# A change to a kernel

A Trainium2 kernel in Tile for eight cores. Each change is traced through the code before it is run; then its result is given, and at the end why.

## The reference

~~~python
import numpy as np
import jax
import jax.numpy as jnp
def _softmax(x, axis=-1):
    return jax.nn.softmax(x, axis=axis)
def _gelu(x):
    return jax.nn.gelu(x, approximate=True)
def _silu(x):
    return jax.nn.silu(x)
def _sigmoid(x):
    return jax.nn.sigmoid(x)
def _layernorm(x, axis=-1, eps=1e-05):
    m = jnp.mean(x, axis=axis, keepdims=True)
    v = jnp.var(x, axis=axis, keepdims=True)
    return (x - m) / jnp.sqrt(v + eps)
def _scatter_add(tgt, idx, src, axis=0):
    return tgt.at[idx].add(src)
def _segment_sum(src, seg, n):
    return jax.ops.segment_sum(src, seg, n)
kernel_name = 'mk_conv_preact_d1_conv_nhwc512_r2_c3d0ce'
def setup_float32(seed: int=0):
    np.random.seed(seed)
    _w = jnp.asarray
    def _rec_inputs():
        import jax
        import jax.numpy as jnp
        _gk = jax.random.key(0)
        x = -0.0003957 + 1 * jax.random.normal(jax.random.fold_in(_gk, 1), (8, 56, 56, 256), jnp.float32)
        return x
    x = _rec_inputs()
    def _L0_conv_setup():
        import jax, jax.numpy as jnp
        import numpy as np
        DIM = 256
        HEADS = 8
        HEAD_DIM = DIM // HEADS
        N_WIN = 7
        TOPK = 4
        SCALE = DIM ** (-0.5)
        def _grid2seq(t, rs):
            B, C, H, W = t.shape
            rh, rw = (H // rs[0], W // rs[1])
            t = t.reshape(B, HEADS, HEAD_DIM, rh, rs[0], rw, rs[1])
            t = t.transpose(0, 1, 3, 5, 4, 6, 2)
            return (t.reshape(B, HEADS, rh * rw, rs[0] * rs[1], HEAD_DIM), rh, rw)
        def _seq2grid(t, rh, rw, rs):
            B, m, nreg, _, d = t.shape
            t = t.reshape(B, m, rh, rw, rs[0], rs[1], d)
            t = t.transpose(0, 1, 6, 2, 4, 3, 5)
            return t.reshape(B, m * d, rh * rs[0], rw * rs[1])
        key = jax.random.key(0)
        ks = jax.random.split(key, 7)
        B, H, W = (8, 56, 56)
        x = jax.random.normal(ks[0], (B, H, W, DIM), dtype=jnp.float32)
        qkv_w = jax.random.normal(ks[1], (3 * DIM, DIM), dtype=jnp.float32) * DIM ** (-0.5)
        qkv_b = jnp.zeros((3 * DIM,), dtype=jnp.float32)
        lepe_w = jax.random.normal(ks[2], (DIM, 1, 3, 3), dtype=jnp.float32) * 0.1
        lepe_b = jnp.zeros((DIM,), dtype=jnp.float32)
        out_w = jax.random.normal(ks[3], (DIM, DIM), dtype=jnp.float32) * DIM ** (-0.5)
        out_b = jnp.zeros((DIM,), dtype=jnp.float32)
        return {'x': x, 'qkv_w': qkv_w, 'qkv_b': qkv_b, 'lepe_w': lepe_w, 'lepe_b': lepe_b, 'out_w': out_w, 'out_b': out_b}
    _L0_conv_all = _L0_conv_setup()
    _L0_conv_in = {k: v for k, v in _L0_conv_all.items() if k in ('qkv_w', 'qkv_b', 'lepe_w', 'lepe_b', 'out_w', 'out_b')}
    del _L0_conv_all
    return {'x': x, 'L0_conv_qkv_w': _L0_conv_in['qkv_w'], 'L0_conv_qkv_b': _L0_conv_in['qkv_b'], 'L0_conv_lepe_w': _L0_conv_in['lepe_w'], 'L0_conv_lepe_b': _L0_conv_in['lepe_b'], 'L0_conv_out_w': _L0_conv_in['out_w'], 'L0_conv_out_b': _L0_conv_in['out_b']}
def reference_float32(x, L0_conv_qkv_w, L0_conv_qkv_b, L0_conv_lepe_w, L0_conv_lepe_b, L0_conv_out_w, L0_conv_out_b):
    import jax
    import jax.numpy as jnp
    def _L0_conv_ref(x, qkv_w, qkv_b, lepe_w, lepe_b, out_w, out_b):
        import jax, jax.numpy as jnp
        import numpy as np
        DIM = 256
        HEADS = 8
        HEAD_DIM = DIM // HEADS
        N_WIN = 7
        TOPK = 4
        SCALE = DIM ** (-0.5)
        def _grid2seq(t, rs):
            B, C, H, W = t.shape
            rh, rw = (H // rs[0], W // rs[1])
            t = t.reshape(B, HEADS, HEAD_DIM, rh, rs[0], rw, rs[1])
            t = t.transpose(0, 1, 3, 5, 4, 6, 2)
            return (t.reshape(B, HEADS, rh * rw, rs[0] * rs[1], HEAD_DIM), rh, rw)
        def _seq2grid(t, rh, rw, rs):
            B, m, nreg, _, d = t.shape
            t = t.reshape(B, m, rh, rw, rs[0], rs[1], d)
            t = t.transpose(0, 1, 6, 2, 4, 3, 5)
            return t.reshape(B, m * d, rh * rs[0], rw * rs[1])
        xc = x.transpose(0, 3, 1, 2)
        N, C, H, W = xc.shape
        rs = (H // N_WIN, W // N_WIN)
        qkv = jnp.einsum('nchw,oc->nohw', xc, qkv_w) + qkv_b[None, :, None, None]
        q, k, v = jnp.split(qkv, 3, axis=1)
        def pool(t):
            t = t.reshape(N, C, N_WIN, rs[0], N_WIN, rs[1])
            return t.mean(axis=(3, 5))
        q_r = jax.lax.stop_gradient(pool(q)).transpose(0, 2, 3, 1).reshape(N, N_WIN * N_WIN, C)
        k_r = jax.lax.stop_gradient(pool(k)).reshape(N, C, N_WIN * N_WIN)
        a_r = q_r @ k_r
        _, idx_r = jax.lax.top_k(a_r, TOPK)
        idx_r = jnp.broadcast_to(idx_r[:, None], (N, HEADS, N_WIN * N_WIN, TOPK))
        qs, rh, rw = _grid2seq(q, rs)
        ks_, _, _ = _grid2seq(k, rs)
        vs, _, _ = _grid2seq(v, rs)
        bsz, nh, kv_nreg, kv_rsz, hd = ks_.shape
        q_nreg = qs.shape[2]
        idx = idx_r[:, :, :, :, None, None]
        key_g = jnp.take_along_axis(ks_[:, :, None], idx, axis=3)
        val_g = jnp.take_along_axis(vs[:, :, None], idx, axis=3)
        key_g = key_g.reshape(bsz, nh, q_nreg, TOPK * kv_rsz, hd)
        val_g = val_g.reshape(bsz, nh, q_nreg, TOPK * kv_rsz, hd)
        attn = jnp.einsum('bhnqd,bhnkd->bhnqk', qs * SCALE, key_g)
        attn = jax.nn.softmax(attn, axis=-1)
        out = jnp.einsum('bhnqk,bhnkd->bhnqd', attn, val_g)
        out = _seq2grid(out, rh, rw, rs)
        lepe = jax.lax.conv_general_dilated(v, lepe_w, window_strides=(1, 1), padding='SAME', feature_group_count=DIM, dimension_numbers=('NCHW', 'OIHW', 'NCHW'))
        lepe = lepe + lepe_b[None, :, None, None]
        out = out + lepe
        out = jnp.einsum('nchw,oc->nohw', out, out_w) + out_b[None, :, None, None]
        return out.transpose(0, 2, 3, 1)
    def _gn(v, G=32, eps=1e-05):
        B_, H_, W_, C_ = v.shape
        g = v.reshape(B_, H_, W_, G, C_ // G)
        m = jnp.mean(g, axis=(1, 2, 4), keepdims=True)
        s = jnp.var(g, axis=(1, 2, 4), keepdims=True)
        return ((g - m) / jnp.sqrt(s + eps)).reshape(v.shape)
    def _ln_c(v, eps=1e-06):
        m = jnp.mean(v, axis=-1, keepdims=True)
        s = jnp.var(v, axis=-1, keepdims=True)
        return (v - m) / jnp.sqrt(s + eps)
    def _ln_t(v, eps=1e-05):
        m = jnp.mean(v, axis=-1, keepdims=True)
        s = jnp.var(v, axis=-1, keepdims=True)
        return (v - m) / jnp.sqrt(s + eps)
    def _to_tokens(v):
        B_, H_, W_, C_ = v.shape
        return v.reshape(B_, H_ * W_, C_)
    def _from_tokens(t, like):
        return t.reshape(like.shape)
    x = x + _L0_conv_ref(_gn(x), L0_conv_qkv_w, L0_conv_qkv_b, L0_conv_lepe_w, L0_conv_lepe_b, L0_conv_out_w, L0_conv_out_b)
    return x
_drawn_inputs = setup_float32
def setup_float32(seed=0):
    import zlib
    import numpy as np
    out = dict(_drawn_inputs(seed))
    spreads = {'L0_conv_qkv_b': (0.0, 0.1), 'L0_conv_lepe_b': (0.0, 0.1), 'L0_conv_out_b': (0.0, 0.1)}
    factors = {}
    for name, (base, spread) in spreads.items():
        noise = np.random.default_rng([zlib.crc32(name.encode()), seed]).standard_normal(out[name].shape)
        drawn = base * np.exp(spread * noise) if base else spread * noise
        out[name] = jnp.asarray(drawn.astype(out[name].dtype))
    for name, factor in factors.items():
        out[name] = (out[name] * factor).astype(out[name].dtype)
    return out
def setup_inputs():
    return {k: jnp.asarray(v).astype(jnp.bfloat16) for k, v in setup_float32(0).items()}
def reference(**inputs):
    out = reference_float32(**{k: v.astype(jnp.float32) for k, v in inputs.items()})
    return jax.tree.map(lambda v: v.astype(jnp.bfloat16), out)
~~~

## The kernel

This version passes the check below. Parts that the changes do not touch are left out, as marked.

~~~python
from contextlib import ExitStack
import numpy as np
import ml_dtypes
import concourse.bass as bass
from concourse import mybir
from concourse.libnrt import PhysicalAddress, logical_to_physical_core_id, get_dma_mask_from_physical
bf = mybir.dt.bfloat16
f32 = mybir.dt.float32
i32 = mybir.dt.int32
u32 = mybir.dt.uint32
ET = mybir.EngineType
AF = mybir.ActivationFunctionType
ALU = mybir.AluOpType
AX = mybir.AxisListType
REC = 386
def input_shard_spec():
    return {"x": (("core_a", "core_b", "hbm"), None, None, None)}
def kernel(tc, ins, outs):
    nc = tc.nc
    PE, V, A, G, SP = nc.tensor, nc.vector, nc.scalar, nc.gpsimd, nc.sync
    x = ins["x"]
    qkv_w, qkv_b = ins["L0_conv_qkv_w"], ins["L0_conv_qkv_b"]
    lepe_w, lepe_b = ins["L0_conv_lepe_w"], ins["L0_conv_lepe_b"]
    out_w, out_b = ins["L0_conv_out_w"], ins["L0_conv_out_b"]
    out = outs[0]
    outf = out[:, :, :, :].rearrange("b h w c -> b (h w) c")
    cb = np.zeros((128, 128 + 8 + 128 + 32), np.float32)
    for c in range(96):
        cb[c, 264 + c % 32] = 1.0
    cb[:, :128] = np.eye(128)
    for p in range(112):
        cb[p, 128 + (p % 14) // 2] = 1.0 / 64
    cb[:, 136:264] = 1.0
    cf = np.zeros((128, 258), np.float32)
    for p in range(128):
        cf[p, (p // 8) * 8:(p // 8) * 8 + 8] = 1.0 / 392
    cf[:, 128:256] = np.eye(128)
    for p in range(128):
        cf[p, 256 + (p // 32) % 2] = 1.0
    cb_d = nc.inline_tensor(cb.astype(ml_dtypes.bfloat16), name="cb_const")
    cf_d = nc.inline_tensor(cf, name="cf_const")
    with tc.sbuf_pool(name="sb", bufs=1) as p, tc.tile_pool(name="dr", bufs=1, space=bass.MemoryType.DRAM) as dp, ExitStack() as es:
        pro = es.enter_context(ExitStack())
        pp0 = pro.enter_context(tc.psum_pool(name="ps0", bufs=1))
        banks = [pp0.tile([128, 512], f32, name=f"B{i}")[:] for i in range(8)]
        S, O, M = [], [], []
        VD = dp.tile([2, 128, 3364], bf, name="VD")
        cbt = p.tile([128, 296], bf, name="cbt")
        cft = p.tile([128, 258], f32, name="cft")
        x_sb = [p.tile([112, 4, 256], bf, name=f"x{s}") for s in range(7)]
        w_sb = p.tile([128, 6, 256], bf, name="w_sb")
        NXL = 5
        XL = [p.tile([128, 2, 4, 580], bf, name=f"XL{i}") for i in range(NXL)]
        XA = XL[0][:].rearrange("p e g x -> p (e g x)")
        WT = XA[:, 0:1536].rearrange("p (h c) -> p h c", h=2)
        wo_sb = XA[:, 1536:2048].rearrange("p (k c) -> p k c", k=2)
        brow = XA[0:1, 2048:3328]
        iexp = XA[0:49, 3328:3524].rearrange("p (r k) -> p r k", k=4)
        lwx = p.tile([96, 8, 3], bf, name="lwx")
        NDR = 4
        R = [dp.tile([8, 448, 256], bf, name=f"R{s}") if s < NDR else p.tile([112, 7, 1024], bf, name=f"R{s}") for s in range(7)]
        R2 = [dp.tile([8, 448, 256], bf, name=f"R2{s}") for s in range(7)]
        bad_me = p.tile([16, 16], f32, name="bad_me")
        bad_all = p.tile([16, 8, 16], f32, name="bad_all")
        xf = x[:, :, :, :].rearrange("b h w c -> (b h w) c")
        A.dma_start(out=cbt[:], in_=cb_d[:, :])
        A.dma_start(out=brow[0:1, 1024:1280], in_=out_b[:].unsqueeze(0))
        for s in range(7):
            SP.dma_start(out=x_sb[s][:], in_=xf[448 * s:448 * s + 448, :].rearrange("(p t) c -> p t c", t=4))
        SP.dma_start(out=w_sb[:], in_=qkv_w[:, :].rearrange("(k p) c -> p k c", p=128))
        SP.dma_start(out=cft[:], in_=cf_d[:, :])
        SP.dma_start(out=wo_sb, in_=out_w[:, :].rearrange("(k p) c -> p k c", p=128))
        SP.dma_start(out=brow[0:1, 0:256], in_=qkv_b[0:256].unsqueeze(0))
        for e in range(2):
            SP.dma_start(out=brow[0:1, 512 + 128 * e:640 + 128 * e].rearrange("o (k d) -> o k d", d=32),
                         in_=qkv_b[512:768].unsqueeze(0).rearrange("o (k e d) -> o e k d", k=4, e=2)[:, e])
            SP.dma_start(out=brow[0:1, 768 + 128 * e:896 + 128 * e].rearrange("o (k d) -> o k d", d=32),
                         in_=lepe_b[:].unsqueeze(0).rearrange("o (k e d) -> o e k d", k=4, e=2)[:, e])
        lwn = p.tile([32, 8, 9], bf, name="lwn")
        SP.dma_start(out=lwn[:], in_=lepe_w[:, :, :, :].rearrange("(k c) o a b -> c k (o a b)", c=32))
        I = cbt[:, 0:128]
        ones = cbt[:, 136:264]
        A.preload_act_table_set("natural_log_exp_and_others")
        with tc.collective(replica_groups=[list(range(8))], shared_outs=[r[:] for r in R + R2] + [bad_all[:]], sems=9) as cc, tc.manual_schedule():
            mm = PE.matmul
            xT = [p.tile([128, 2, 448], bf, name=f"xT{s}") for s in range(7)]
            KV = p.tile([128, 49, REC], bf, name="KV")
            VTs = [p.tile([128, 2, 8, 58], bf, name=f"VTs{i}") for i in range(2)]
            VTs += [XL[4][:].rearrange("p e g x -> p (e g x)")[:, 928 * i:928 * i + 928].rearrange("p (e r w) -> p e r w", e=2, r=8)
                    for i in range(5)]
            for i in range(7):
# ... lines 92 to 96 left out
            WoT = p.tile([128, 2, 256], bf, name="WoT")
            WTs = p.tile([128, 2, 768], bf, name="WTs")
            ob_b = p.tile([128, 256], bf, name="ob_b")
            wz = p.tile([128, 512], bf, name="wz")
            V.memset(wz[:], 0.0)
            def warm(n, b):
                for _ in range(n):
                    mm((banks[b] if isinstance(b, int) else b)[:, 0:512], wz[:, 0:128], wz[:], start=True, stop=True)
            def wt_part(h):
                bk = [banks[5], banks[2]] if h == 0 else [banks[3], banks[0]]
                for k in range(6):
                    b = bk[0][:, k * 128:k * 128 + 128] if k < 4 else bk[1][:, (k - 4) * 128:(k - 4) * 128 + 128]
                    mm(b, w_sb[:, k, h * 128:h * 128 + 128], I, start=True, stop=True)
                A.copy(WT[:, h, 0:512], bk[0][:, 0:512])
                A.copy(WT[:, h, 512:768].rearrange("p (e k d) -> p e k d", e=2, k=4),
                       bk[1][:, 0:256].rearrange("p (k e d) -> p e k d", k=4, e=2))
            epst = p.tile([128, 1], f32, name="epst")
            G.memset(epst[:], 1e-5)
            dgl = p.tile([96, 24, 32], bf, name="dgl")
            wop = w_sb[:, 0:2, :].rearrange("p a c -> p (a c)").rearrange("p (k e c) -> p k e c", k=2, e=2)
            def add_bias(s):
                G.tensor_tensor(x_sb[s][:], x_sb[s][:], ob_b[0:112, :].unsqueeze(1).to_broadcast([112, 4, 256]), ALU.add)
            warm(8, 4)
            NST, NPT = 6, 4
            stg = [p.tile([128, 4, REC], bf, name=f"stg{i}") for i in range(NST)]
            XS = stg[5][:].rearrange("p k c -> p (k c)")
# ... lines 123 to 125 left out
            sums = p.tile([128, 7], f32, name="sums")
            PT = [p.tile([128, 1024], bf, name=f"PT{i}") for i in range(NPT)]
            junk = PT[0][:, 0:448]
            st = p.tile([128, 4], f32, name="st")
            pbank = banks[7]
            for s in range(7):
                for h in range(2):
                    tb = banks[(2 * s + h) % 4]
                    tv = tb[:, 0:448].rearrange("p (r i k t) -> p t i r k", r=7, i=8, k=2, t=4)
                    for t in range(4):
                        lh = x_sb[s][:, t, h * 128:h * 128 + 128]
                        mm(tv[:, t], lh, I[0:112, 0:112], start=True, stop=True)
                        mm(pbank[:, h * 49 + s * 7:h * 49 + s * 7 + 7], lh, cbt[0:112, 128:135],
                           start=(t == 0), stop=(t == 3))
                        if h == 1:
                            mm(banks[4][:, 0:128], lh, lh, start=(s == 0 and t == 0), stop=(s == 6 and t == 3))
                    A.copy(xT[s][:, h, :], tb[:, 0:448])
                    if h == 0 and s < 6:
                        V.scalar_tensor_tensor(junk, xT[s][:, h, :], 1.0, xT[s][:, h, :], ALU.mult, ALU.mult,
                                               accum_out=sums[:, s:s + 1])
                if s == 0:
                    mm(banks[5][:, 0:256], ones[0:1, :], brow[0:1, 1024:1280], start=True, stop=True)
                    A.copy(ob_b[:], banks[5][:, 0:256])
                add_bias(s)
            for h in range(2):
                wt_part(h)
            for k in range(2):
                for e in range(2):
# ... lines 154 to 171 left out
            mean = p.tile([128, 2], f32, name="mean")
            var = p.tile([128, 2], f32, name="var")
            rstd = p.tile([128, 2], f32, name="rstd")
# ... lines 175 to 184 left out
            bcol = p.tile([128, 6], f32, name="bcol")
# ... lines 186 to 192 left out
            mhl = p.tile([128, 2, 2], bf, name="mhl")
# ... lines 194 to 196 left out
            load = {"A": 0.0, "V": 1500.0}
            def on_act(cols):
                ca, cv = (61 + cols) / 1.2, (65 + cols) / 0.96
                if load["A"] + ca <= load["V"] + cv:
                    load["A"] += ca
                    return True
                load["V"] += cv
                return False
            nb, nbank = [0], [5]
            def bank():
                b = banks[nb[0] % nbank[0]]
                nb[0] += 1
                return b
            def kproj(s):
                for f in range(2):
                    b = bank()
                    for h in range(2):
                        mm(b[:, 0:448], WTs[:, h, 256 + f * 128:384 + f * 128], xT[s][:, h, :], start=(h == 0), stop=(h == 1))
                    for e in range(2):
                        o = KV[:, s * 7:s * 7 + 7, f * 128 + e * 64:f * 128 + e * 64 + 64]
                        i = b[:, 0:448].rearrange("p (r q) -> p r q", q=64)
                        if on_act(448):
                            A.activation(o, i, AF.Copy, scale=cft[:, 256 + e:257 + e])
                        else:
                            V.tensor_scalar(o, i, cft[:, 256 + e:257 + e], None, ALU.mult)
            def vproj(r0):
                n = min(4, 49 - r0)
                b = bank()
# ... lines 225 to 259 left out
            ar = p.tile([49, 49], f32, name="ar")
            mx = p.tile([49, 8], f32, name="mx")
            mi = p.tile([49, 8], u32, name="mi")
            mib = p.tile([49, 4], bf, name="mib")
            ix = p.tile([1, 196], i32, name="ix")
# ... lines 265 to 275 left out
            beff = p.tile([128, 4], f32, name="beff")
            bL = p.tile([128, 2], f32, name="bL")
            bt = p.tile([128, 4], f32, name="bt")
# ... lines 279 to 281 left out
            Q = [p.tile([128, 2, 448], bf, name=f"Q{i}") for i in range(2)]
            On = [p.tile([128, 4, 2, 128], bf, name=f"On{i}") for i in range(2)]
            OL = [p.tile([128, 2, 448], bf, name=f"OL{i}") for i in range(2)]
            rc = p.tile([128, 49, 4], f32, name="rc")
# ... lines 286 to 290 left out
            okc = p.tile([128, 1], f32, name="okc")
            okb = p.tile([128, 1], bf, name="okb")
            bad = p.tile([1, 1], i32, name="bad")
            badf = p.tile([1, 1], f32, name="badf")
            rmax = p.tile([128, 2], f32, name="rmax")
            def gather(n, to=None, share=True):
                s, j = divmod(n, 7)
                to = stg[n % NST] if to is None else to
# ... lines 299 to 310 left out
                        V.tensor_copy(to[:, k, :].bitcast(f32), KV32[:, bass.ds(regs["V"][4 * n + k], REC // 2)])
                for k in range(nv, 4):
                    v = regs[s][j * 4 + k]
                    G.tensor_copy(to[:, k, :].bitcast(f32), KV32[:, bass.ds(v, REC // 2)])
            def scores(n):
                s, j = divmod(n, 7)
                t, st_ = S[n % 2], stg[n % NST]
                for k in range(4):
                    for f in range(2):
                        for b in range(2):
                            mm(t[:, b, f * 256 + k * 64:f * 256 + k * 64 + 64],
                               st_[64 * b:64 * b + 64, k, f * 128:f * 128 + 128],
                               Q[s % 2][64 * b:64 * b + 64, f, j * 64:j * 64 + 64], start=True, stop=True,
                               tile_position=(64 * b, 0))
            def expo(n):
                A.activation(PT[n % NPT][:].rearrange("p (k b q) -> p b k q", b=2, q=64),
                             S[n % 2][:].rearrange("p b (k q) -> p b k q", q=64), AF.Exp, scale=0.0625)
            def av(n, pt=None, sg=None):
                pt, sg = PT[n % NPT] if pt is None else pt, stg[n % NST] if sg is None else sg
                c = n % 2 * 132
                for f in range(2):
                    for k in range(4):
                        for e in range(2):
                            mm(O[0][:, e, c + f * 65:c + f * 65 + 65],
                               pt[64 * e:64 * e + 64, (f * 4 + k) * 128:(f * 4 + k) * 128 + 128],
                               sg[64 * e:64 * e + 64, k, 256 + f * 64:321 + f * 64],
                               start=(k == 0), stop=(k == 3), tile_position=(64 * e, 0))
            def norm(n, m):
                c = n % 2
                V.reciprocal(rc[:, n:n + m, :].rearrange("p r (e f) -> p r e f", e=2),
                             O[0][:, :, 0:264].rearrange("p e (r x) -> p r e x", r=2)[:, c:c + m, :, 64:66])
                for n in range(n, n + m):
                    s, j = divmod(n, 7)
                    q, rp = divmod(j, 2)
                    Ov = O[0][:, :, n % 2 * 132:n % 2 * 132 + 132].rearrange("p e (f x) -> p e f x", f=2)
                    r_ = rc[:, n, :].rearrange("p (e f) -> p e f", e=2)
                    for b in range(2):
                        P_ = slice(64 * b, 64 * b + 64)
                        V.tensor_tensor(On[s % 2][64 * rp:64 * rp + 64, q].rearrange("p e (f b d) -> p e f b d", f=2, b=2)[:, :, :, b],
                                        Ov[P_, :, :, 32 * b:32 * b + 32], r_[P_].unsqueeze(3).to_broadcast([64, 2, 2, 32]), ALU.mult)
# ... lines 351 to 354 left out
            spare = []
            def mbank():
                if spare:
                    return spare.pop(0)
                if not M:
                    return bank()
                mi_[0] += 1
                return M[mi_[0] % 2]
            def qproj(s, f, fin=None):
                b = mbank()
                for h in range(2):
                    mm(b[:, 0:448], WTs[:, h, f * 128:f * 128 + 128], xT[s][:, h, :], start=(h == 0), stop=(h == 1))
                if s > 1 and f == 0 or s < 1 and on_act(448):
                    A.activation(Q[s % 2][:, f, :], b[:, 0:448], AF.Identity, bias=beff[:, f:f + 1])
                else:
                    V.tensor_scalar(Q[s % 2][:, f, :], b[:, 0:448], beff[:, f:f + 1], None, ALU.add)
            def vt(s, es=(0, 1)):
                bs = {e: mbank() for e in es}
                for j in range(7):
# ... lines 374 to 391 left out
            Lb = {}
            def shift(s):
                for dx in range(3):
                    SP.dma_start(out=XL[s % NXL][32 * dx:32 * dx + 32, :, :, 0:578].rearrange("p e g x -> p (e g) x"),
                                 in_=VD[:, :, 464 * s + dx:464 * s + dx + 578].rearrange("e (g c) x -> c (e g) x", c=32))
            def lepe(s, e):
                Lb[s, e] = mbank()
                for a in range(3):
                    for g in range(4):
                        mm(Lb[s, e][32 * g:32 * g + 32, 0:448].rearrange("p (i w) -> p i w", i=8),
                           dgl[:, (2 * g + e) * 3 + a, :],
                           XL[s % NXL][0:96, e, g, :].rearrange("p (r w) -> p r w", w=58)[:, a:a + 8, 0:56],
                           start=(a == 0), stop=(a == 2), tile_position=(0, 32 * g))
            def ot(s, e):
                L = Lb[s, e]
                for q in range(4):
                    if q < 3:
                        o = L[:, 0:448].rearrange("p (i r j) -> p r i j", i=8, r=7)[:, 2 * q:2 * q + 2]
                        mm(o, On[s % 2][:, q, e, :], I, start=False, stop=True, skip_group_check=True)
                    else:
                        o = L[:, 0:448].rearrange("p (i r j) -> p r i j", i=8, r=7)[:, 6]
                        mm(o, On[s % 2][:, q, e, :], I[:, 0:64], start=False, stop=True, skip_group_check=True)
                if s == 6 and e == 0:
                    A.activation(OL[s % 2][:, e, :], L[:, 0:448], AF.Identity, bias=bL[:, e:e + 1])
                else:
                    V.tensor_scalar(OL[s % 2][:, e, :], L[:, 0:448], bL[:, e:e + 1], None, ALU.add)
            Pb = {}
            def proj(s, t):
                if t % 2 == 0:
                    Pb[s] = mbank()
                b = Pb[s]
                for e in range(2):
                    mm(b[0:112, (t % 2) * 256:(t % 2) * 256 + 256],
                       OL[s % 2][:, e, :].rearrange("p (w t) -> p t w", t=4)[:, t], WoT[:, e, :], start=(e == 0),
                       stop=(e == 1 and not (s == 6 and t > 1)))
                if s == 6 and t > 1:
                    mm(b[0:112, (t % 2) * 256:(t % 2) * 256 + 256], I[0:112, 0:112], x_sb[s][:, t, :], start=False, stop=True)
                if s == 6 and t == 3:
                    A.copy(x_sb[s][:, 2:4, :], b[0:112, 0:512].rearrange("p (t c) -> p t c", t=2))
                elif t % 2 == 1:
                    V.tensor_tensor(x_sb[s][:, t - 1:t + 1, :], b[0:112, 0:512].rearrange("p (t c) -> p t c", t=2),
                                    x_sb[s][:, t - 1:t + 1, :], ALU.add)
            def send(s, R, sem):
                for arm in tc.SwitchCoreId([ET.Pool], n=128):
                    rank = arm.logical % 8
                    dst = logical_to_physical_core_id(arm.logical - rank, arm.node_id_4, trn_type="TRN2")
                    mask = get_dma_mask_from_physical(arm.pa.phys, dst)
                    pa = PhysicalAddress.from_phys(dst, node_id=arm.node_id_4)
                    if rank != 0:
                        cc.remote_dma(R[s][rank].rearrange("(p t) c -> p t c", t=4) if sem == 8 or s < NDR else
                                      R[s][:, rank - 1].rearrange("p (t c) -> p t c", t=4), x_sb[s][:], remote_sem=cc.sems[sem],
                                      pid=pa.pnc, routing_id=pa.rid, dma_engine_mask=mask)
                    elif sem == 0:
                        cc.wait_entry_barrier(synchronizes=[r[:] for r in R])
            def store(s, R, sem):
                for arm in tc.SwitchCoreId([ET.SP, ET.Pool], n=128):
                    if arm.logical % 8:
                        continue
                    dst = logical_to_physical_core_id(arm.logical, arm.node_id_4, trn_type="TRN2")
                    n = 0
                    for r in range(1, 8):
                        ph = logical_to_physical_core_id(arm.logical + r, arm.node_id_4, trn_type="TRN2")
                        n += bin(get_dma_mask_from_physical(ph, dst)).count("1")
                    own(s)
                    if sem == 8 and s < 6:
                        continue
                    if sem == 8:
                        n *= 7
                    for z in range(7) if sem == 8 else [s]:
                        if z == (0 if sem == 8 else s):
                            cc.wait_inc(cc.sems[sem], n, acquire=[r[:] for r in R] if sem == 8 else [R[s][:]])
                        for r in range(1, 8):
                            if sem == 8 or s < NDR:
                                SP.dma_start(out=outf[r, 448 * z:448 * z + 448, :], in_=R[z][r])
                            else:
                                SP.dma_start(out=outf[r, 448 * z:448 * z + 448, :].rearrange("(p t) c -> p (t c)", t=4),
                                             in_=R[z][:, r - 1])
            def all_ordinary():
                z = rc[:].rearrange("p n k -> p (n k)")
                V.tensor_scalar(okj, z, 1e-30, 1e30, ALU.max, ALU.min)
                V.scalar_tensor_tensor(okj, okj, 1.0, z, ALU.mult, ALU.not_equal, accum_out=okc[:])
                V.tensor_copy(okb[:], okc[:])
                b = mbank()
                mm(b[:, 0:1], ones, okb[:], start=True, stop=True)
                V.tensor_scalar(bad_me[:], b[0:16, 0:1].to_broadcast([16, 16]), 0.5, None, ALU.is_gt)
                n = cc.remote_dma_broadcast_einops(bad_all[:], bad_me[:], remote_sem=cc.sems[7], repeat="R p f -> S p R f")
                cc.wait_inc(cc.sems[7], n, acquire=[bad_all[:]])
                V.reduce_sum(badf[:], bad_all[0:1].rearrange("p r f -> p (r f)"), axis=AX.X)
                V.tensor_copy(bad[:], badf[:])
            def again():
                sg, pq, pt = stg[0], PT[0], PT[1]
                for s in range(7):
                    SP.dma_start(out=x_sb[s][:], in_=xf[448 * s:448 * s + 448, :].rearrange("(p t) c -> p t c", t=4))
                    add_bias(s)
                    shift(s)
                    for f in range(2):
                        qproj(s, f)
                    for m in range(7 * s, 7 * s + 7):
                        j = m % 7
                        gather(m, sg, False)
                        for f in range(2):
                            b = mbank()
                            for k in range(4):
                                for h in range(2):
                                    mm(b[64 * h:64 * h + 64, k * 128:k * 128 + 128], Q[s % 2][64 * h:64 * h + 64, f, j * 64:j * 64 + 64],
                                       sg[64 * h:64 * h + 64, k, f * 128:f * 128 + 128], start=True, stop=True,
                                       tile_position=(64 * h, 64 * h))
                            bv = b[:, 0:512].rearrange("p (k e q) -> p e k q", e=2, q=64)
                            V.tensor_reduce(rmax[:], bv, op=ALU.max, axis=AX.XY)
                            V.tensor_scalar(rmax[:], rmax[:], -0.0625, None, ALU.mult)
                            for e in range(2):
                                A.activation(pq[:, f * 512:f * 512 + 512].rearrange("p (k e q) -> p e k q", e=2, q=64)[:, e], bv[:, e],
                                             AF.Exp, scale=0.0625, bias=rmax[:, e:e + 1])
                            b = mbank()
                            for k in range(4):
                                mm(b[:, k * 128:k * 128 + 128], pq[:, f * 512 + k * 128:f * 512 + k * 128 + 128], I, start=True, stop=True)
                            V.tensor_copy(pt[:, f * 512:f * 512 + 512], b[:, 0:512])
                        av(m, pt, sg)
                        norm(m, 1)
                    for e in range(2):
                        lepe(s, e)
                        ot(s, e)
                    for t in range(4):
                        proj(s, t)
                    send(s, R2, 8)
                    store(s, R2, 8)
            def own(s):
                SP.dma_start(out=outf[0, 448 * s:448 * s + 448, :].rearrange("(p t) c -> p t c", t=4), in_=x_sb[s][:])
            END = [(7 * s + 6) // 2 for s in range(7)]
            work = [[] for _ in range(26)]
            add = lambda P, f, *a: work[P].append((f, a))
# ... lines 523 to 528 left out
            for s in range(6):
                P = END[s]
# ... lines 531 to 547 left out
                if s == 1:
                    add(P - 1, store, 0, R, 0)
                for t in range(4):
                    add(P, proj, s, t)
                add(P, send, s, R, s)
                if s > 0:
                    add(P, store, s, R, s)
            add(23, lepe, 6, 0)
            add(23, lepe, 6, 1)
            add(25, ot, 6, 0)
            add(25, ot, 6, 1)
            for t in range(4):
                add(25, proj, 6, t)
            add(25, send, 6, R, 6)
            add(25, store, 6, R, 6)
            for s in range(3, 7):
                kproj(s)
                if s == 5:
# ... lines 566 to 590 left out
            S.extend(pp.tile([128, 2, 512], f32, name=f"S{i}") for i in range(2))
            O.append(pp.tile([128, 2, 512], f32, name="O"))
            M.extend(pp.tile([128, 512], f32, name=f"M{i}") for i in range(2))
# ... lines 594 to 615 left out
                    f(*a)
            for f, a in work[25]:
                f(*a)
                if f is ot and a[1]:
                    warm(2, S[1][:, 0])
            all_ordinary()
            flag = nc.values_load(bad[0:1, 0:1], min_val=0, max_val=128,
                                  skip_runtime_bounds_check_because="a sum of 128 comparisons")
            with tc.If(flag != 0, preferred_fallthrough_block=False):
                again()
~~~

## The check

Each version is built for the chip and then run in the instruction-level simulator with its race detector on. The run must end, and the outputs must be finite and agree with the reference within bounds. A version can fail by a data race, a semaphore race, a deadlock, NaN or inf, wrong values, a read of memory that it has not written, or a refusal by the build. The simulator fills memory that was never written with NaN and refuses most reads of bytes that still belong to an earlier tile. Tile gives a tile its slot at its first write; tiles of one tag take their slots in the order in which the code first writes them, while other ready work may be reordered; a deadlock over slots is found when the kernel is built. The race detector takes semaphore waits and drains, with what follows from them, as order. Queue order serves between TensorE's matmuls and transposes, except in the row-tile case below; on another engine it does not order a compute instruction's write after an earlier compute instruction's read, whatever the distance. It also counts as data races, when nothing orders them, two engines on one PSUM bank and 32-partition quadrant, reads included; two matmuls from different row tiles of one tiling mode into one bank and quadrant; and two Pool instructions in which different Q7 cores both read or both write the same 16 partitions, the cores being counted from each operand's start partition. A wait on an engine's compute instruction covers its earlier compute instructions. Most reads of SBUF or PSUM bytes last written under another tensor's name are refused, padding included.

## Change 1, to the kernel above

~~~diff
--- before.py
+++ after.py
@@ -24,13 +24,17 @@
     out_w, out_b = ins["L0_conv_out_w"], ins["L0_conv_out_b"]
     out = outs[0]
     outf = out[:, :, :, :].rearrange("b h w c -> b (h w) c")
-    cb = np.zeros((128, 128 + 8 + 128 + 32), np.float32)
+    cb = np.zeros((128, 128 + 8 + 128 + 32 + 14), np.float32)
     for c in range(96):
         cb[c, 264 + c % 32] = 1.0
     cb[:, :128] = np.eye(128)
     for p in range(112):
         cb[p, 128 + (p % 14) // 2] = 1.0 / 64
     cb[:, 136:264] = 1.0
+    for p in range(128):
+        cb[p, 296 + (p % 16) // 4] = 1.0 / 64
+        if p < 96:
+            cb[p, 307 + (p % 12) // 4] = 1.0 / 64
     cf = np.zeros((128, 258), np.float32)
     for p in range(128):
         cf[p, (p // 8) * 8:(p // 8) * 8 + 8] = 1.0 / 392
@@ -45,9 +49,18 @@
         banks = [pp0.tile([128, 512], f32, name=f"B{i}")[:] for i in range(8)]
         S, O, M = [], [], []
         VD = dp.tile([2, 128, 3364], bf, name="VD")
-        cbt = p.tile([128, 296], bf, name="cbt")
+        cbt = p.tile([128, 310], bf, name="cbt")
         cft = p.tile([128, 258], f32, name="cft")
-        x_sb = [p.tile([112, 4, 256], bf, name=f"x{s}") for s in range(7)]
+        PIECE = [(112, 4)] * 6 + [(128, 2), (96, 2)]
+        x_sb = [p.tile([n, t, 256], bf, name=f"x{s}") for s, (n, t) in enumerate(PIECE)]
+        def px(ap, s):
+            ap = ap[448 * min(s, 6):448 * min(s, 6) + 448, :]
+            if s < 6:
+                return ap.rearrange("(p t) c -> p (t c)", t=4)
+            return ap.rearrange("(i w t) c -> i w (t c)", i=8, t=2)[:, 0:16] if s == 6 else \
+                ap.rearrange("(i w t) c -> i w (t c)", i=8, t=2)[:, 16:28]
+        def sx(ap, s):
+            return ap
         w_sb = p.tile([128, 6, 256], bf, name="w_sb")
         NXL = 5
         XL = [p.tile([128, 2, 4, 580], bf, name=f"XL{i}") for i in range(NXL)]
@@ -58,15 +71,18 @@
         iexp = XA[0:49, 3328:3524].rearrange("p (r k) -> p r k", k=4)
         lwx = p.tile([96, 8, 3], bf, name="lwx")
         NDR = 4
-        R = [dp.tile([8, 448, 256], bf, name=f"R{s}") if s < NDR else p.tile([112, 7, 1024], bf, name=f"R{s}") for s in range(7)]
-        R2 = [dp.tile([8, 448, 256], bf, name=f"R2{s}") for s in range(7)]
+        R = [dp.tile([8, 448, 256], bf, name=f"R{s}") if s < NDR else p.tile([n, 7, 256 * t], bf, name=f"R{s}")
+             for s, (n, t) in enumerate(PIECE)]
+        R2 = [dp.tile([8, n * t, 256], bf, name=f"R2{s}") for s, (n, t) in enumerate(PIECE)]
         bad_me = p.tile([16, 16], f32, name="bad_me")
         bad_all = p.tile([16, 8, 16], f32, name="bad_all")
         xf = x[:, :, :, :].rearrange("b h w c -> (b h w) c")
         A.dma_start(out=cbt[:], in_=cb_d[:, :])
         A.dma_start(out=brow[0:1, 1024:1280], in_=out_b[:].unsqueeze(0))
-        for s in range(7):
-            SP.dma_start(out=x_sb[s][:], in_=xf[448 * s:448 * s + 448, :].rearrange("(p t) c -> p t c", t=4))
+        def load_x(s):
+            SP.dma_start(out=sx(x_sb[s][:].rearrange("p t c -> p (t c)"), s), in_=px(xf, s))
+        for s in range(8):
+            load_x(s)
         SP.dma_start(out=w_sb[:], in_=qkv_w[:, :].rearrange("(k p) c -> p k c", p=128))
         SP.dma_start(out=cft[:], in_=cf_d[:, :])
         SP.dma_start(out=wo_sb, in_=out_w[:, :].rearrange("(k p) c -> p k c", p=128))
@@ -81,7 +97,7 @@
         I = cbt[:, 0:128]
         ones = cbt[:, 136:264]
         A.preload_act_table_set("natural_log_exp_and_others")
-        with tc.collective(replica_groups=[list(range(8))], shared_outs=[r[:] for r in R + R2] + [bad_all[:]], sems=9) as cc, tc.manual_schedule():
+        with tc.collective(replica_groups=[list(range(8))], shared_outs=[r[:] for r in R + R2] + [bad_all[:]], sems=10) as cc, tc.manual_schedule():
             mm = PE.matmul
             xT = [p.tile([128, 2, 448], bf, name=f"xT{s}") for s in range(7)]
             KV = p.tile([128, 49, REC], bf, name="KV")
@@ -115,7 +131,8 @@
             dgl = p.tile([96, 24, 32], bf, name="dgl")
             wop = w_sb[:, 0:2, :].rearrange("p a c -> p (a c)").rearrange("p (k e c) -> p k e c", k=2, e=2)
             def add_bias(s):
-                G.tensor_tensor(x_sb[s][:], x_sb[s][:], ob_b[0:112, :].unsqueeze(1).to_broadcast([112, 4, 256]), ALU.add)
+                n, t = PIECE[s]
+                G.tensor_tensor(x_sb[s][:], x_sb[s][:], ob_b[0:n, :].unsqueeze(1).to_broadcast([n, t, 256]), ALU.add)
             warm(8, 4)
             NST, NPT = 6, 4
             stg = [p.tile([128, 4, REC], bf, name=f"stg{i}") for i in range(NST)]
@@ -131,14 +148,19 @@
             for s in range(7):
                 for h in range(2):
                     tb = banks[(2 * s + h) % 4]
-                    tv = tb[:, 0:448].rearrange("p (r i k t) -> p t i r k", r=7, i=8, k=2, t=4)
-                    for t in range(4):
-                        lh = x_sb[s][:, t, h * 128:h * 128 + 128]
-                        mm(tv[:, t], lh, I[0:112, 0:112], start=True, stop=True)
-                        mm(pbank[:, h * 49 + s * 7:h * 49 + s * 7 + 7], lh, cbt[0:112, 128:135],
-                           start=(t == 0), stop=(t == 3))
+                    if s < 6:
+                        tv = tb[:, 0:448].rearrange("p (r i k t) -> p t i r k", r=7, i=8, k=2, t=4)
+                        parts = [(s, t, tv[:, t], 128) for t in range(4)]
+                    else:
+                        parts = [(6, t, tb[:, 0:256].rearrange("p (r i k t) -> p t i r k", r=4, i=8, k=4, t=2)[:, t], 296) for t in range(2)]
+                        parts += [(7, t, tb[:, 256:448].rearrange("p (r i k t) -> p t i r k", r=3, i=8, k=4, t=2)[:, t], 303) for t in range(2)]
+                    for z, (pc, t, o, m) in enumerate(parts):
+                        n = PIECE[pc][0]
+                        lh = x_sb[pc][:, t, h * 128:h * 128 + 128]
+                        mm(o, lh, I[0:n, 0:n], start=True, stop=True)
+                        mm(pbank[:, h * 49 + s * 7:h * 49 + s * 7 + 7], lh, cbt[0:n, m:m + 7], start=(z == 0), stop=(z == 3))
                         if h == 1:
-                            mm(banks[4][:, 0:128], lh, lh, start=(s == 0 and t == 0), stop=(s == 6 and t == 3))
+                            mm(banks[4][:, 0:128], lh, lh, start=(s == 0 and z == 0), stop=(s == 6 and z == 3))
                     A.copy(xT[s][:, h, :], tb[:, 0:448])
                     if h == 0 and s < 6:
                         V.scalar_tensor_tensor(junk, xT[s][:, h, :], 1.0, xT[s][:, h, :], ALU.mult, ALU.mult,
@@ -147,6 +169,7 @@
                     mm(banks[5][:, 0:256], ones[0:1, :], brow[0:1, 1024:1280], start=True, stop=True)
                     A.copy(ob_b[:], banks[5][:, 0:256])
                 add_bias(s)
+            add_bias(7)
             for h in range(2):
                 wt_part(h)
             for k in range(2):
@@ -411,10 +434,7 @@
                     else:
                         o = L[:, 0:448].rearrange("p (i r j) -> p r i j", i=8, r=7)[:, 6]
                         mm(o, On[s % 2][:, q, e, :], I[:, 0:64], start=False, stop=True, skip_group_check=True)
-                if s == 6 and e == 0:
-                    A.activation(OL[s % 2][:, e, :], L[:, 0:448], AF.Identity, bias=bL[:, e:e + 1])
-                else:
-                    V.tensor_scalar(OL[s % 2][:, e, :], L[:, 0:448], bL[:, e:e + 1], None, ALU.add)
+                V.tensor_scalar(OL[s % 2][:, e, :], L[:, 0:448], bL[:, e:e + 1], None, ALU.add)
             Pb = {}
             def proj(s, t):
                 if t % 2 == 0:
@@ -423,14 +443,49 @@
                 for e in range(2):
                     mm(b[0:112, (t % 2) * 256:(t % 2) * 256 + 256],
                        OL[s % 2][:, e, :].rearrange("p (w t) -> p t w", t=4)[:, t], WoT[:, e, :], start=(e == 0),
-                       stop=(e == 1 and not (s == 6 and t > 1)))
-                if s == 6 and t > 1:
-                    mm(b[0:112, (t % 2) * 256:(t % 2) * 256 + 256], I[0:112, 0:112], x_sb[s][:, t, :], start=False, stop=True)
-                if s == 6 and t == 3:
-                    A.copy(x_sb[s][:, 2:4, :], b[0:112, 0:512].rearrange("p (t c) -> p t c", t=2))
-                elif t % 2 == 1:
+                       stop=(e == 1))
+                if t % 2 == 1:
                     V.tensor_tensor(x_sb[s][:, t - 1:t + 1, :], b[0:112, 0:512].rearrange("p (t c) -> p t c", t=2),
                                     x_sb[s][:, t - 1:t + 1, :], ALU.add)
+            def lepe_p(s):
+                w0, w = (0, 32) if s == 6 else (32, 24)
+                Lb[s] = mbank()
+                for e in range(2):
+                    for a in range(3):
+                        for g in range(4):
+                            mm(Lb[s][32 * g:32 * g + 32, e * 8 * w:e * 8 * w + 8 * w].rearrange("p (i w) -> p i w", i=8),
+                               dgl[:, (2 * g + e) * 3 + a, :],
+                               XL[6 % NXL][0:96, e, g, :].rearrange("p (r w) -> p r w", w=58)[:, a:a + 8, w0:w0 + w],
+                               start=(a == 0 and e == 0), stop=(a == 2), skip_group_check=True, tile_position=(0, 32 * g))
+            def ot_p(s):
+                w0, r = (0, 4) if s == 6 else (256, 3)
+                for e in range(2):
+                    L = Lb[s][:, e * 64 * r:e * 64 * r + 64 * r]
+                    o = L.rearrange("p (i r j) -> p r i j", i=8, r=r)
+                    for q in range(2):
+                        full = s == 6 or q == 0
+                        mm(o[:, 2 * q:2 * q + 2] if full else o[:, 2], On[0][:, q + 2 * (s - 6), e, :], I if full else I[:, 0:64],
+                           start=False, stop=True, skip_group_check=True)
+                for e in range(2):
+                    L = Lb[s][:, e * 64 * r:e * 64 * r + 64 * r]
+                    if e == 0 and s == 7:
+                        A.activation(OL[0][:, e, w0:w0 + 64 * r], L, AF.Identity, bias=bL[:, e:e + 1])
+                    else:
+                        V.tensor_scalar(OL[0][:, e, w0:w0 + 64 * r], L, bL[:, e:e + 1], None, ALU.add)
+            def proj_p(s):
+                w0, n = (0, 128) if s == 6 else (256, 96)
+                b = mbank()
+                for t in range(2):
+                    for e in range(2):
+                        mm(b[0:n, t * 256:t * 256 + 256], OL[0][:, e, w0:w0 + 2 * n].rearrange("p (w t) -> p t w", t=2)[:, t], WoT[:, e, :],
+                           start=(e == 0), stop=(e == 1 and not (s == 7 and t == 1)))
+                    if s == 7 and t == 1:
+                        mm(b[0:n, 256:512], I[0:n, 0:n], x_sb[s][:, 1, :], start=False, stop=True)
+                m = 512 if s == 6 else 256
+                V.tensor_tensor(x_sb[s][:].rearrange("p t c -> p (t c)")[:, 0:m], b[0:n, 0:m],
+                                x_sb[s][:].rearrange("p t c -> p (t c)")[:, 0:m], ALU.add)
+                if s == 7:
+                    A.copy(x_sb[s][:, 1, :], b[0:n, 256:512])
             def send(s, R, sem):
                 for arm in tc.SwitchCoreId([ET.Pool], n=128):
                     rank = arm.logical % 8
@@ -438,8 +493,9 @@
                     mask = get_dma_mask_from_physical(arm.pa.phys, dst)
                     pa = PhysicalAddress.from_phys(dst, node_id=arm.node_id_4)
                     if rank != 0:
-                        cc.remote_dma(R[s][rank].rearrange("(p t) c -> p t c", t=4) if sem == 8 or s < NDR else
-                                      R[s][:, rank - 1].rearrange("p (t c) -> p t c", t=4), x_sb[s][:], remote_sem=cc.sems[sem],
+                        t = PIECE[s][1]
+                        cc.remote_dma(R[s][rank].rearrange("(p t) c -> p t c", t=t) if sem == 9 or s < NDR else
+                                      R[s][:, rank - 1].rearrange("p (t c) -> p t c", t=t), x_sb[s][:], remote_sem=cc.sems[sem],
                                       pid=pa.pnc, routing_id=pa.rid, dma_engine_mask=mask)
                     elif sem == 0:
                         cc.wait_entry_barrier(synchronizes=[r[:] for r in R])
@@ -453,19 +509,17 @@
                         ph = logical_to_physical_core_id(arm.logical + r, arm.node_id_4, trn_type="TRN2")
                         n += bin(get_dma_mask_from_physical(ph, dst)).count("1")
                     own(s)
-                    if sem == 8 and s < 6:
+                    if sem == 9 and s < 7:
                         continue
-                    if sem == 8:
-                        n *= 7
-                    for z in range(7) if sem == 8 else [s]:
-                        if z == (0 if sem == 8 else s):
-                            cc.wait_inc(cc.sems[sem], n, acquire=[r[:] for r in R] if sem == 8 else [R[s][:]])
+                    cc.wait_inc(cc.sems[sem], n * (8 if sem == 9 else 1), acquire=[r[:] for r in R] if sem == 9 else [R[s][:]])
+                    for z in range(8) if sem == 9 else [s]:
                         for r in range(1, 8):
-                            if sem == 8 or s < NDR:
-                                SP.dma_start(out=outf[r, 448 * z:448 * z + 448, :], in_=R[z][r])
+                            if sem == 9 or s < NDR:
+                                i_ = R[z][r].rearrange("(p t) c -> p (t c)", t=4) if z < 6 else \
+                                    R[z][r].rearrange("(i w t) c -> i w (t c)", i=8, t=2)
                             else:
-                                SP.dma_start(out=outf[r, 448 * z:448 * z + 448, :].rearrange("(p t) c -> p (t c)", t=4),
-                                             in_=R[z][:, r - 1])
+                                i_ = sx(R[z][:, r - 1], z)
+                            SP.dma_start(out=px(outf[r], z), in_=i_)
             def all_ordinary():
                 z = rc[:].rearrange("p n k -> p (n k)")
                 V.tensor_scalar(okj, z, 1e-30, 1e30, ALU.max, ALU.min)
@@ -474,15 +528,16 @@
                 b = mbank()
                 mm(b[:, 0:1], ones, okb[:], start=True, stop=True)
                 V.tensor_scalar(bad_me[:], b[0:16, 0:1].to_broadcast([16, 16]), 0.5, None, ALU.is_gt)
-                n = cc.remote_dma_broadcast_einops(bad_all[:], bad_me[:], remote_sem=cc.sems[7], repeat="R p f -> S p R f")
-                cc.wait_inc(cc.sems[7], n, acquire=[bad_all[:]])
+                n = cc.remote_dma_broadcast_einops(bad_all[:], bad_me[:], remote_sem=cc.sems[8], repeat="R p f -> S p R f")
+                cc.wait_inc(cc.sems[8], n, acquire=[bad_all[:]])
                 V.reduce_sum(badf[:], bad_all[0:1].rearrange("p r f -> p (r f)"), axis=AX.X)
                 V.tensor_copy(bad[:], badf[:])
             def again():
                 sg, pq, pt = stg[0], PT[0], PT[1]
                 for s in range(7):
-                    SP.dma_start(out=x_sb[s][:], in_=xf[448 * s:448 * s + 448, :].rearrange("(p t) c -> p t c", t=4))
-                    add_bias(s)
+                    for z in [s] if s < 6 else [6, 7]:
+                        load_x(z)
+                        add_bias(z)
                     shift(s)
                     for f in range(2):
                         qproj(s, f)
@@ -508,15 +563,20 @@
                             V.tensor_copy(pt[:, f * 512:f * 512 + 512], b[:, 0:512])
                         av(m, pt, sg)
                         norm(m, 1)
-                    for e in range(2):
+                    for e in range(2) if s < 6 else []:
                         lepe(s, e)
                         ot(s, e)
-                    for t in range(4):
+                    for t in range(4) if s < 6 else []:
                         proj(s, t)
-                    send(s, R2, 8)
-                    store(s, R2, 8)
+                    for z in [s] if s < 6 else [6, 7]:
+                        if s == 6:
+                            lepe_p(z)
+                            ot_p(z)
+                            proj_p(z)
+                        send(z, R2, 9)
+                        store(z, R2, 9)
             def own(s):
-                SP.dma_start(out=outf[0, 448 * s:448 * s + 448, :].rearrange("(p t) c -> p t c", t=4), in_=x_sb[s][:])
+                SP.dma_start(out=px(outf[0], s), in_=sx(x_sb[s][:].rearrange("p t c -> p (t c)"), s))
             END = [(7 * s + 6) // 2 for s in range(7)]
             work = [[] for _ in range(26)]
             add = lambda P, f, *a: work[P].append((f, a))
@@ -552,14 +612,16 @@
                 add(P, send, s, R, s)
                 if s > 0:
                     add(P, store, s, R, s)
-            add(23, lepe, 6, 0)
-            add(23, lepe, 6, 1)
-            add(25, ot, 6, 0)
-            add(25, ot, 6, 1)
-            for t in range(4):
-                add(25, proj, 6, t)
-            add(25, send, 6, R, 6)
-            add(25, store, 6, R, 6)
+            add(23, lepe_p, 6)
+            add(23, ot_p, 6)
+            add(24, lepe_p, 7)
+            add(24, proj_p, 6)
+            add(24, send, 6, R, 6)
+            add(24, store, 6, R, 6)
+            add(25, ot_p, 7)
+            add(25, proj_p, 7)
+            add(25, send, 7, R, 7)
+            add(25, store, 7, R, 7)
             for s in range(3, 7):
                 kproj(s)
                 if s == 5:
@@ -616,7 +678,7 @@
                     f(*a)
             for f, a in work[25]:
                 f(*a)
-                if f is ot and a[1]:
+                if f is ot_p:
                     warm(2, S[1][:, 0])
             all_ordinary()
             flag = nc.values_load(bad[0:1, 0:1], min_val=0, max_val=128,
~~~

### Trace

1. The hunks in order:
   - `cb`/`cbt` widen from 296 to 310 columns, adding pooling masks at 296 and 303.
   - `x_sb` goes from seven tiles to eight through `PIECE`. Tiles 6 and 7 are [128,2,256] and [96,2,256]. `px`/`sx` shape the DRAM and SBUF sides.
   - `R` and `R2` gain an eighth entry, and `load_x` is added.
   - `sems` goes from 9 to 10, and `add_bias` is sized per piece.
   - The transpose, pooling and Gram loop takes `parts`.
   - `ot`/`proj` lose their s=6 cases; `lepe_p`, `ot_p` and `proj_p` are added.
   - `send`/`store` use semaphore 9 for the retry. `all_ordinary` moves to semaphore 8.
   - `again`, `own`, the work table and the warm test follow.

2. Masks. The width is 128+8+128+32+14 = 310, matching the tile.
   - Piece 6 reads `296:303`. `(p % 16) // 4` fills 296..299, and 300..302 stay zero.
   - Piece 7 reads `303:310`. `307 + (p % 12) // 4` fills 307..309, which are local columns 4..6.
   - Partition p of piece 6 is i*16+w with four pairs to a region, so the masks select regions 0..3 and 4..6. Each region sums 32 pairs twice, times 1/64.
   - The ones at 264..295 are untouched.

3. Transposes, s=6.
   - Piece 6 writes columns 0:256 as (r=4, i=8, k=4, t=2), seen as [i,r,k]: 8*4*4 = 128 columns against `I[0:128,0:128]`.
   - Piece 7 writes 256:448: 8*3*4 = 96 columns against `I[0:96,0:96]`.
   - Order i, then r*4+k, equals partition order i*16+w, or i*12+w.
   - Each `start=True` clears bits of finished columns only. `pbank` starts at z=0 and adds over three more matmuls. The Gram group closes at s=6, z=3.

4. Does `add_bias(7)` come too early for the transposes? It is written after the loop that reads `x_sb[7]`, so the dependency follows program order. `ob_b` covers 128 partitions and was written at s=0. Every Pool operand of `add_bias` starts at partition 0, so each core keeps its own partitions.

5. Space. The old `R[6]` took 7*1024*2 = 14336 bytes per partition; the new pair takes 7168 twice. `x_sb[6]` went from 2048 to 1024 twice. `cbt` grows by 28 bytes. Growth is negligible.

6. `px` and `sx`. For s<6 both sides are [112,1024].
   - For s=6 the DRAM side is `"(i w t) c -> i w (t c)"` then `[:, 0:16]`, that is [8,16,512]. The SBUF side is [128,512], since `sx` returns its argument.
   - Does this address correctly? Both hold 65536 elements in the same order, p = i*16+w. The SBUF side keeps its partitions in dim 0, as the Trainium skill's DMA page requires.
   - Piece 7 is [8,12,512] against [96,512], with 49152 elements each.
   - Does the builder demand equal shapes? No printed line settles it. Matmuls here already pair [i,r,k] outputs with flat operands, but that is another instruction. The point stays open as a risk of refusal.

7. `lepe_p(6)`: one bank, with e=0 in 0:256 and e=1 in 256:512. Piece 7 uses 0:192 and 192:384.
   - `start=(a == 0 and e == 0)` runs once for each g, on quadrant g. Does e=1 add onto stale data? The start clears the whole bank in that quadrant, so the first e=1 write finds clear bits and overwrites, as the Trainium skill's PSUM page states.
   - e=1 never starts, so the e=0 sums and bits survive for `ot_p`. All lepe matmuls are in row tile 0.

8. `ot_p`. For s=6, q=0,1 reads `On[0][:, 0]` and `[:, 1]`, regions 0..3. For s=7 it reads indices 2 and 3, with `I[:, 0:64]` taking region 6 only.
   - Output j is 256/(8*4) = 8, and 192/(8*3) = 8.
   - `OL[0]` gets 0:256 and then 256:448, ordered i, r, j. `proj_p` splits that into (w t): n=128 and n=96 columns, ending at 448. This matches `x_sb` partitions.

9. Two engines on one bank. In `ot_p(7)` ScalarE reads e=0 and VectorE e=1 of the same bank, and in `proj_p(7)` VectorE reads 0:256 while ScalarE reads 256:512. Does nothing order them? Dependencies are tracked by bank, and a same-bank pair of two engines within one tensor is serialised, reads included. These accesses are on one tile, so that closes it. The two writes to `x_sb[7]` are disjoint.

10. `proj_p` accumulation. t=0 finishes before t=1's start clears the bank's bits; data stays. For s=7, t=1 the identity matmul adds `x_sb[7][:, 1]` before the stop. Output partitions start at 0. Operands are bf16 from SBUF.

11. Schedule. `ot_p(6)` in work[23] needs regions 42..45, pairs 21 and 22. The loop body is left out. `END` is 3 for region 6 and 6 for region 13, the pairs that hold these regions; if pair P is normalised by the end of work[P], pair 22 is ready. `ot_p(7)` at 25 needs region 48, as the old `ot` did.
    - With `M` alternating and no spare banks, `lepe_p(6)` takes one bank and `ot_p(6)` drains it. `lepe_p(7)` takes the other, `proj_p(6)` the first, and `proj_p(7)` the second after `ot_p(7)`. No live bank is overwritten.

12. Semaphores. Pieces use 0..7, the flag 8 and the retry 9, within `sems=10`.
    - `store` 0..7 waits n once each; the retry waits n*8 at s=7 after eight sends, and s<7 continues.
    - In work[24] rank 0 waits for sends that other ranks issue without needing anything that rank 0 does behind that wait, so no cycle forms.
    - `R[6][:, rank - 1]` is [128,512], split to [128,2,256], equal to `x_sb[6]`. `R[7]` fits likewise. `acquire` names the tensors read.

13. Retry. `again` loads and biases pieces 6 and 7, then runs `lepe_p`, `ot_p`, `proj_p`, send and store for each. `R2[6][r]` as [8,16,512] matches `px`. `store` removes no wait; the old first-trip wait is now before the loop.

14. Weighing. Layouts, bits, counts and banks close. The riskiest new access is the [8,16,512] to [128,512] DMA: equal count and order with partitions in dim 0 close its addressing, leaving only a possible shape refusal. The unseen loop is a smaller doubt. The forecast is a pass, with refusal by the build the leading alternative.

Verdict before the run: it passes the check (chance of passing: 71 in 100).

### Result

The version passed the check.

## Why change 1 passed

A near version gave wrong values:

~~~text
AssertionError: relative error 7.471531e-02 > 2e-2
assert 0.07471530517579207 < 0.02
~~~

From that version to this one:

~~~diff
--- before.py
+++ after.py
@@ -457,5 +457,5 @@
                                dgl[:, (2 * g + e) * 3 + a, :],
                                XL[6 % NXL][0:96, e, g, :].rearrange("p (r w) -> p r w", w=58)[:, a:a + 8, w0:w0 + w],
-                               start=(a == 0), stop=(a == 2), tile_position=(0, 32 * g))
+                               start=(a == 0 and e == 0), stop=(a == 2), skip_group_check=True, tile_position=(0, 32 * g))
             def ot_p(s):
                 w0, r = (0, 4) if s == 6 else (256, 3)
~~~

The near version breaks in `lepe_p`, which puts both halves of a piece into one bank: columns 0:256 and 256:512 for piece 6, 0:192 and 192:384 for piece 7. The sums stay open, because `ot_p` later adds attention with `start=False`.

The rule is on the Trainium skill's PSUM page. A starting matmul clears the written-bits, not the data, of the whole 2 KiB bank in each quadrant it writes. A matmul without start adds where the bit is set and overwrites where it is clear.

In the near version, `start=(a == 0)` also fires at e=1. For each g it clears quadrant g's bits over the finished e=0 columns. The sums remain as data, but `ot_p`'s e=0 matmuls then overwrite them. The convolution term is lost for the e=0 channels of the last 448 tokens: finite and wrong, which fits relative error 7.47e-02 against 2e-2. The message names no lines, but the two versions differ only in this call.

With `start=(a == 0 and e == 0)` each quadrant starts once per piece. The first e=1 write finds clear bits and overwrites; later writes add, and the e=0 bits survive for `ot_p`. The added `skip_group_check=True` accompanies a group with no start of its own; a build without it is not run.

On a chip. No chip run of this version is shown, and a pass in the simulator leaves that open.

The trace in hindsight. Step 7 decided it: it names the single start per quadrant, the overwrite by e=1, and the survival of the e=0 sums and bits. Step 14 nevertheless ranked the DMA shape as the riskiest access, while the near run points to the start flag.

Step 12 is false in "`store` 0..7 waits n once each", and likewise in "the retry waits n*8 at s=7": `cc.wait_inc` by default executes nothing and only announces the count, and later reads and writes of the tensors in `acquire` wait. Its totals n and n*8 are right, and the conclusion stands.

The pass settles step 6's doubt: the build takes [8,16,512] against [128,512]. Step 11 rested on the left-out loop and on an assumption of no spare banks. Whether the retry in step 13 was ever entered is not shown.

To carry over. When two accumulations that must stay open are packed into one PSUM bank and quadrant, check that only the first matmul issued there starts, and that the second uses disjoint columns whose bits that start left clear.
